# A change to a kernel

A Trainium2 kernel in raw Bass. Each change is traced through the code before it is run; then its result is given, and at the end why.

## The inputs

From the reference program:

~~~python
kernel_name = 'mk_gnn_ffn_d1_gnn_r8_3ebd99'
~~~

The reference program's inputs, by name, type and shape:

~~~text
x: float32 [6250, 256]
src: int32 [206250]
dst: int32 [206250]
edge_weight: float32 [206250]
L0_gnn_W6: float32 [256, 256]
L0_gnn_b6: float32 [256]
L0_gnn_W7: float32 [256, 256]
L0_gnn_b7: float32 [256]
L0_gnn_Wp: float32 [256, 256]
L0_gnn_bp: float32 [256]
L0_ffn_gamma: float32 [256]
L0_ffn_beta: float32 [256]
L0_ffn_Wr: float32 [256, 8]
L0_ffn_br: float32 [8]
L0_ffn_W1: float32 [8, 256, 512]
L0_ffn_b1: float32 [8, 512]
L0_ffn_W2: float32 [8, 512, 256]
L0_ffn_b2: float32 [8, 256]
~~~

## The kernel

This version passes the check below. Parts that the changes do not touch are left out, as marked.

~~~python
from contextlib import ExitStack
import concourse.bass as bass
from concourse import mybir
F32 = mybir.dt.float32
BF16 = mybir.dt.bfloat16
I32 = mybir.dt.int32
U32 = mybir.dt.uint32
ALU = mybir.AluOpType
ACT = mybir.ActivationFunctionType
AX_X = mybir.AxisListType.X
RMAX = bass.bass_isa.ReduceOp.max
P = 128
TG = 8
# ... lines 14 to 18 left out
GPI = 8
# ... lines 20 to 23 left out
PT = 2
# ... lines 25 to 27 left out
CHUNKS = 24
# ... lines 29 to 35 left out
MERGED_PAIRS = 10, 11
PAIR_SLOTS, PAIR_EVERY = 4, 3
# ... lines 38 to 44 stand in the diff
HUGE_EW = 2.0 ** 40
def ceil_div(a, b):
    return -(-a // b)
class Links:
    def __init__(self, eng, sem):
        self.eng, self.sem, self.base, self.n = eng, sem, 0, 0
    def at(self, base):
        self.base, self.n = base, 0
        return self
    def __call__(self, ins, wait=None):
        self.n += 1
        ins.then_inc(self.sem, 1)
        if wait:
            wait(self.eng, self.sem, self.base + self.n)
        else:
            self.eng.wait_ge(self.sem, self.base + self.n)
def gnn_moe_kernel(nc, A):
    x, src, dst, ew = A["x"], A["src"], A["dst"], A["edge_weight"]
    out = A["out"]
    N, D = A["n_nodes"], x.shape[1]
    E8 = src.shape[1]
    NG = A["n_groups"]
    NE = A["n_experts"]
    H = A["hidden"]
    KD = D // P
    HC = H // P
    NIT = E8 // (TG * GPI)
    FULL, REM = NG // GPI, NG % GPI
    NPAIR = ceil_div(N, PT * P)
    NB = NPAIR * PT
    XB_ALL = ceil_div(N, P)
# ... lines 76 to 84 left out
    L1_GROUPS = NG - G0
# ... lines 86 to 91 left out
    XB = NB // X_LOADS
    with ExitStack() as ctx:
        def sb(name, shape, dt=F32):
            return ctx.enter_context(nc.sbuf_tensor(name, shape, dt))
        def sem(name):
            return ctx.enter_context(nc.semaphore(name))
# ... lines 98 to 103 left out
        FILL, TRASH = NE * CAP, NE * CAP + P
        sorted_x = nc.dram_tensor("sorted_x", (TRASH + PT * P, PAY), F32, kind="Internal").ap()
        acc = nc.dram_tensor("acc", (NB * P, D), F32, kind="Internal").ap()
# ... lines 107 to 123 left out
        b6c, b7c, gac, bec = (cols[:, KD * i:KD * (i + 1)] for i in range(4))
        b1c = cols[:, 4 * KD:]
        iota_f = sb("iota_f", [P, P])
# ... lines 127 to 129 left out
        ident = sb("ident", [P, P])
        zrow = sb("zrow", [P, 2, PT, ROW])
        zr_all = sb("zr_all", [P, 2 * PT * D])
        zr = zr_all[:, :].rearrange("p (a t n) -> p a t n", a=2, t=PT)
        hT = sb("hT", [P, KD, PT * P])
        pay0 = sb("pay0", [P, PAY])
        tok_i = sb("tok_i", [P, NB], I32)
# ... lines 137 to 143 stand in the diff
        mv = sb("mv", [P, NB, 2])
        rv = sb("rv", [P, 4, NB])
# ... lines 146 to 161 left out
        OHG_W = TG * WIN // 2
# ... lines 163 to 172 left out
        o_xp = o_ohg + OHG_W
        o_a = o_xp + XP_W
        o_sc = o_a + A_W
        def area(first, words):
            return arena[:, first:first + words]
# ... lines 178 to 217 left out
        def taker(first, last):
            at = [first]
# ... lines 220 to 256 left out
        valid = l2(PT)
        trash = l2(PT)
# ... lines 259 to 264 stand in the diff
        hs = moe(2, HC, P)
        xe = moe(XB_RING, PAY)
        xeT = moe(2, KD, P)
        w_e = moe(2, 1)
        row_e = moe(XB_RING, 1).bitcast(I32)
        ye = moe(2, D)
        n_blk = moe(NE)
# ... lines 272 to 279 stand in the diff
        exp_i = moe(P).bitcast(I32)
        fill_i = moe(NE).bitcast(I32)
# ... lines 282 to 291 left out
        bank = [ctx.enter_context(nc.psum_tensor(f"bank{i}", [P, 512], F32)) for i in range(8)]
        def split(ap, a):
            return ap.rearrange("p (a n) -> p a n", a=a)
        ps_do = bank[2][:, 0:3 * NB]
        ps_xT = split(bank[4][:, :], KD)
        ps_feat = split(bank[5][:, :], PT)
        ps_b = [bank[i][:, 0:KEYS] for i in (3, 4)]
        ps_ap = bank[2][:, 0:ROW]
        ps_seg = bank[0][:, 0:ROW]
        ps_z = bank[1][0:GROWS, 0:ROW]
        ps_T = split(bank[6][:, :], KD)
# ... lines 303 to 315 stand in the diff
        zero_made, l2_consts_in = sem("zero_made"), sem("l2_consts_in")
        iota_made, dve_setup, src_made = sem("iota_made"), sem("dve_setup"), sem("src_made")
# ... lines 318 to 329 left out
        applied, zcd_ready, zd_stored, zk_in = (
            sems(n, 2) for n in ("applied", "zcd_ready", "zd_stored", "zk_in"))
        chunk_in = sems("chunk_in", 2)
        gathered = sems("gathered", RING)
        ohg_ready, s_ready, c_ready, seg_done = (sem(n) for n in ("ohg_ready", "s_ready", "c_ready", "seg_done"))
        zs_ready, z_mm, zc_ready = sem("zs_ready"), sem("z_mm"), sem("zc_ready")
        z_stored = sems("z_stored", 2)
        z_in = [sems(f"z_in{L}_", 2) for L in range(2)]
# ... lines 338 to 340 left out
        xb_in, proj_mm, ln_links, x1_ready, u_ready, z_ready, zT_mm, zT_ready = (
            sem(n) for n in ("xb_in", "proj_mm", "ln_links", "x1_ready", "u_ready", "z_ready", "zT_mm", "zT_ready"))
        lg_mm, router_links, delta_ready, tanh_ready, wf_ready, wT_mm, wT_ready = (
            sem(n) for n in ("lg_mm", "router_links", "delta_ready", "tanh_ready", "wf_ready", "wT_mm", "wT_ready"))
        b2_mm, acc_ready, acc_stored, place_links, placed, mask_links = (
            sem(n) for n in ("b2_mm", "acc_ready", "acc_stored", "place_links", "placed", "mask_links"))
        sent = sem("sent")
        w1_in, w2_in = sem("w1_in"), sem("w2_in")
        count_links, counted, pay0_made, filled = (
            sem(n) for n in ("count_links", "counted", "pay0_made", "filled"))
        xe_in = sems("xe_in", XB_RING)
        w1_made, w2_made, cols_made, b1_made = (sem(n) for n in ("w1_made", "w2_made", "cols_made", "b1_made"))
        xe_T, xe_ready, h_mm, gelu_done, y_mm, y_ready, y_added = (
            sem(n) for n in ("xe_T", "xe_ready", "h_mm", "gelu_done", "y_mm", "y_ready", "y_added"))
# ... lines 355 to 362 left out
        SETUP_DONE = 1
# ... lines 364 to 369 stand in the diff
            return ap.unsqueeze(1).broadcast_to([P, n, ap.shape[-1]])
        def bc_in(ap, n):
            return ap.unsqueeze(2).broadcast_to([P, ap.shape[-1], n])
        def tiles(ap, it, s):
            return ap[:, bass.ds(it * (GPI * TG) + s * TG, TG)]
        def pair_rows(t, b):
            return t[bass.ds(b * (PT * P), PT * P), :].rearrange("(t p) n -> p t n", p=P)
        PAIRS_FROM = STATS_FROM + X_LOADS
        ONES = 2 * (FULL - PAIRS_FROM) - NPAIR
        NORM_SLOT, XT_SLOT, PRODUCT_SLOT, FEAT_SLOT = (0, 3), (3, 6), (2, 5), (5, 7)
        assert 0 <= ONES
        def degree_iterations(eng, f, between=None):
# ... lines 382 to 389 left out
            def twos(it):
                first = it * 2 - (2 * PAIRS_FROM + ONES)
# ... lines 392 to 450 left out
        STARTS = pair_starts()
# ... lines 452 to 457 stand in the diff
            for n in range(SLOTS):
                c, j = n // 4, n % 4
                f(n, c if c < CHUNKS else None, j, n if n < L1_GROUPS else None, STAGES_AT[n])
# ... lines 461 to 463 left out
        def _(sp):
# ... lines 465 to 475 left out
            def zero_fill(L, first):
                sp.dma_start(zsum[L][first, :], zero_rows).then_inc(z_stored[L], 16)
# ... lines 478 to 481 left out
            end, bulk = E8 - 1, P - 16
# ... lines 483 to 491 left out
            for i, loads in enumerate(again):
                sp.wait_ge(f_norm, ceil_div((i + 1) * E8, PT * D))
                for t, a in loads:
                    sp.dma_start(t, a).then_inc(late_in, 16)
            for i in range(TABLE0_PARTS):
                first, last = i * XB, min((i + 1) * XB, XB_ALL)
# ... lines 498 to 500 left out
            def store_group(L, n):
# ... lines 502 to 505 left out
                sp.dma_start(zsum[L][bass.ds(base, GROWS), :], zc[:, m % 2]).then_inc(z_stored[L], 16)
            def chunk_base(c):
                return sp.value_load(bc_i[0:1, c:c + 1], min_val=0, max_val=ZROWS - 2 * P)
            def store_rows(L, c):
                base = chunk_base(c)
                sp.wait_ge(zcd_ready[L], c + 1)
                if c:
                    sp.wait_ge(zd_stored[L], 16 * c)
                sp.dma_start(zsum[L][bass.ds(base, P), :], zcd[:, c % 2]).then_inc(zd_stored[L], 16)
# ... lines 515 to 522 left out
            def load_pair(L, b, slot, turn, made):
                if made is not None:
                    sp.wait_ge(zr_made[L], made)
                sp.dma_start(zrow[:, slot], pair_rows(zsum[L], b)).then_inc(z_in[L][slot], 16)
            def load_early(b):
                if b == EARLY_PAIRS:
                    sp.wait_ge(zd_stored[0], 16 * CHUNKS)
# ... lines 530 to 532 left out
            def store_table(b):
# ... lines 534 to 536 left out
                else:
                    sp.dma_start(pair_rows(table[1], b), xp[:, bass.ds(b * PT, PT)]).then_inc(p_stored, 16)
            def load_l2_consts():
                for t, a in ((wp, A["Wp"]), (wr, A["Wr"])):
                    sp.dma_start(t, a.rearrange("(k p) n -> p k n", p=P)).then_inc(l2_consts_in, 16)
                for t, a in ((b2s, A["b2"]), (br_bc, A["br"].broadcast_to([P, NE])),
                             (bp_bc, A["bp"].broadcast_to([P, D]))):
                    sp.dma_start(t, a).then_inc(l2_consts_in, 16)
            def load_x(i, b):
                sp.wait_ge(x1_ready, i)
                sp.dma_start(xin, pair_rows(x, b)).then_inc(xb_in, 16)
# ... lines 548 to 553 stand in the diff
                for L in range(2):
                    for i in range(2):
                        zero_fill(L, bass.ds(base + i * P, P))
# ... lines 557 to 567 left out
                def merge_rows(L):
                    sp.wait_ge(zd_stored[L], 16 * (CHUNKS - 1))
                    sp.wait_ge(z_stored[L], 16 * (ZERO_FILLS[L] + LOOP_GROUPS))
                    last_base = chunk_base(CHUNKS - 1)
                    sp.dma_start(zk[:, :], zsum[L][bass.ds(last_base, P), :]).then_inc(zk_in[L], 16)
                merge_rows(0)
                load_early(0)
                for k in range(TAIL):
                    if k == TAIL_FROM:
                        store_rows(0, CHUNKS - 1)
                        sp.wait_ge(applied[0], SLICES * CHUNKS)
# ... lines 579 to 589 left out
                def layer2_slot(n, c, j, g, stages):
                    for i, b, s in stages:
# ... lines 592 to 595 left out
                        else:
                            sp.wait_ge(z_stored[1], 16 * (ZERO_FILLS[1] + min(n, L1_GROUPS)))
                            if b in MERGED_PAIRS:
                                sp.wait_ge(zd_stored[1], 16 * CHUNKS)
                        load_pair(1, b, i % 2, i // 2, i - 1 if i > 1 else None)
                        load_x(i, b)
                    if c is not None and c and j == 0:
                        store_rows(1, c - 1)
                        if c + 1 < CHUNKS:
                            load_chunk(c + 1)
                    if g is not None:
                        store_group(1, g)
# ... lines 608 to 613 stand in the diff
                layer2_slots(layer2_slot)
            with sp.Else():
                for L in range(2):
# ... lines 617 to 630 left out
                    with sp.Fori(0, NPASS) as w:
# ... lines 632 to 636 left out
                        sp.dma_start(zsum[L][bass.ds(w * WIN, WIN), :], zk[0:WIN, :]).then_inc(pass_stored, 16)
# ... lines 638 to 644 left out
                load_l2_consts()
                with sp.Fori(0, NPAIR) as b:
# ... lines 647 to 666 stand in the diff
                         acc[0:whole, :].rearrange("(a r) n -> a (r n)", a=PARTS_OUT)).then_inc(out_stored, 16)
            sp.dma_start(out[whole:N, :], acc[whole:N, :]).then_inc(out_stored, 16)
            sp.wait_ge(out_stored, 32)
        @block.gpsimd
        def _(pool):
# ... lines 672 to 677 left out
            def gathers(L, n):
                m = L * L1_GROUPS + n
                r = m % RING
                if m >= RING:
                    pool.wait_ge(seg_done, m - RING + 1)
                for j in range(TG):
                    col = (G0 + n) * TG + j
                    pool.indirect_dma_start(gat[:, r, j, :], None, table[L],
                                            bass.IndirectOffsetOnAxis(ap=src_i[:, col:col + 1], axis=0)
                                            ).then_inc(gathered[r], 16)
            def send(i, slot, q):
                wait_apart(pool, placed, i + 1)
                if q == 0 or not isinstance(i, int) or i == NPAIR - 1:
# ... lines 691 to 696 stand in the diff
                pool.wait_ge(table_in[0], 16 * TABLE0_PARTS)
# ... lines 698 to 709 stand in the diff
                    pool.wait_ge(src_in, 16)
                    def one(g):
                        wait_apart(pool, idx_in, (g + L * GALL) * 16 + 16)
                        for j in range(TG):
                            pool.indirect_dma_start(gat[:, 0, j, :], None, table[L],
                                                    bass.IndirectOffsetOnAxis(ap=idx[:, j:j + 1], axis=0)
                                                    ).then_inc(e_gathered, 16)
                    with pool.Fori(0, GALL) as g:
                        one(g)
# ... lines 719 to 731 stand in the diff
            dve.memset(zrow[:, 0, 0, :], 0.0).then_inc(zero_made, 1)
            dve.memset(zc[:], 0.0)
# ... lines 734 to 736 left out
            dve.memset(pay0[:, :], 0.0)
# ... lines 738 to 740 left out
            dve.tensor_copy(iota_f[:, :], iota_i)
            dve.tensor_copy(iota_b[:, :], iota_i)
            dve.tensor_copy(iota_key[:, 0:KEYS], key_i)
# ... lines 744 to 750 stand in the diff
            dve.tensor_copy(iota_rep, bc_in(iota_f[:, :], TI))
            dve.wait_ge(src_in, 16)
# ... lines 753 to 757 left out
            for i in range(2):
                dve.wait_ge(part_made, i + 1)
                dve.tensor_tensor(rest[i], w_sb[:, :] if i == 0 else rest[0], w3[:, i, :],
                                  ALU.subtract).then_inc(rest_made, 1)
# ... lines 762 to 941 left out
            def tile_offsets(t):
                _, values = nc.values_load_multi_w_load_instructions(
                    off_i[0:1, t:t + LOADED], [mybir.EngineType.DVE], min_val=0, max_val=P,
                    skip_runtime_bounds_check_because="off_i is clamped to 0..P where it is made")
# ... lines 946 to 1029 left out
            def mask_rows():
                link = Links(dve, mask_links)
                first = float((NPAIR - 1) * PT * P)
# ... lines 1033 to 1041 left out
            def places(i, b, slot):
                place.at(i * PLACE_STEPS)
                dve.wait_ge(wT_mm, i + 1)
                place(dve.tensor_tensor(pos, ps_rank[:, 0:PT], bc_mid(next_of[:, :], PT), ALU.add), wait_apart)
# ... lines 1046 to 1051 left out
            def first_output(i):
                dve.wait_ge(b2_mm, i + 1)
                dve.tensor_tensor(xs, x1, ps_b2, ALU.add).then_inc(acc_ready, 1)
# ... lines 1055 to 1064 left out
            def layer2_slot(n, c, j, g, stages):
                if n + 1 < L1_GROUPS:
# ... lines 1067 to 1094 stand in the diff
                dve.tensor_copy(w1_e[:, j % 2].rearrange("p k h -> p (k h)"),
                                w1_sb[:, bass.ds(e, 1)].rearrange("p a n -> p (a n)")).then_inc(w1_made, 1)
                if j > 1:
                    dve.wait_ge(gelu_done, j - 1)
                dve.tensor_copy(b1_e[:, j % 2], b1c[:, bass.ds(e * HC, HC)]).then_inc(b1_made, 1)
                if j > 1:
                    dve.wait_ge(y_mm, j - 1)
                dve.tensor_copy(w2_e[:, j % 2].rearrange("p c n -> p (c n)"),
                                w2_sb[:, bass.ds(e, 1)].rearrange("p a n -> p (a n)")).then_inc(w2_made, 1)
                dve.wait_ge(xe_in[j % XB_RING], 16 * (j // XB_RING) + 16)
                if j > 1:
                    dve.wait_ge(y_ready, j - 1)
                dve.tensor_copy(w_e[:, j % 2], xe[:, j % XB_RING, bass.ds(e + D, 1)])
# ... lines 1108 to 1123 stand in the diff
                dve.memset(wbase, -float(WIN)).then_inc(pass_moved, 1)
                def before(w):
                    wait_apart(dve, pass_moved, w + M0 + 1)
                    dve.tensor_scalar(wbase, wbase, float(WIN), None, ALU.add).then_inc(pass_moved, 1)
# ... lines 1128 to 1140 left out
                def sums(g, n):
# ... lines 1142 to 1144 left out
                    link(dve.tensor_scalar(relw, tiles_of(rel, g), wbase[:, 0:1], None, ALU.subtract), wait_apart)
                    link(dve.tensor_tensor(oh_s, bc_mid(iota_f[:, 0:WIN], TG), bc_in(relw, WIN), ALU.is_equal),
                         wait_apart)
                    link(dve.tensor_tensor(prod, oh_s, bc_mid(di_bc, TG), ALU.mult), wait_apart)
                    link(dve.tensor_reduce(col8[:, 0], prod, AX_X, ALU.add), wait_apart)
                    link(dve.tensor_tensor(col8[:, 1], col8[:, 0], gat[:, 0, :, D], ALU.mult), wait_apart)
                    dve.tensor_scalar(col8[:, 2], gat[:, 0, :, D], 0.5, None, ALU.max).then_inc(e_t, 1)
                    wait_apart(dve, e_root, n + 1)
                    link(dve.reciprocal(col8[:, 5], col8[:, 3]), wait_apart)
                    link(dve.tensor_tensor(col8[:, 5], col8[:, 5], col8[:, 4], ALU.mult), wait_apart)
                    link(dve.tensor_tensor(col8[:, 5], col8[:, 5], tiles_of(w_sb, g), ALU.mult), wait_apart)
                    dve.tensor_tensor(s_mat[:, 1], oh_s, bc_in(col8[:, 5], WIN), ALU.mult).then_inc(e_s, 1)
                def after(w):
# ... lines 1158 to 1160 left out
                    dve.memset(zk[0:WIN, D:ROW], 1.0).then_inc(pass_out, 1)
                all_passes(dve, L, (degrees, sums), before, degrees_done, after)
            bad = flag(dve)
            with dve.If(bad < 1):
# ... lines 1165 to 1180 left out
                def merge_rows(L):
                    dve.wait_ge(applied[L], SLICES * CHUNKS)
                    dve.wait_ge(zk_in[L], 16)
                    dve.wait_ge(zd_stored[L], 16 * (CHUNKS - 2))
                    dve.tensor_tensor(zcd[:, (CHUNKS - 1) % 2], ps_ap, zk[:, :], ALU.add).then_inc(zcd_ready[L], 1)
                def tail_pair(b):
                    scale_pair(0, b, b, b % 2, b // 2, b - 1 if b > 1 else None, True)
                for k in range(TAIL):
# ... lines 1189 to 1191 left out
                    if k and n < L1_GROUPS:
                        next_matrix(0, n)
                    for b in TAIL_PAIRS[k]:
                        tail_pair(b)
                for b in range(LATE_PAIR, NPAIR):
# ... lines 1197 to 1202 stand in the diff
                                  bc_in(tmin_f.rearrange("p (q t) -> p q t", t=TQ)[:, :, 0], TQ),
                                  ALU.add).then_inc(late_used, 1)
# ... lines 1205 to 1211 left out
                with dve.Fori(0, NPAIR - 1) as b:
                    for s in range(PAIR_SLOTS):
# ... lines 1214 to 1221 stand in the diff
                r, n = s % RING, it * GPI + s
                act.wait_ge(deg_free, n + 1)
                for j in range(ACT_TILES):
                    last = act.activation(oh_lo[:, r, j // TI, :, j % TI], iota_f[:, :], ACT.Square, scale=-1.0,
                                          bias=src_lo_f[:, bass.ds(it * (GPI * TG) + s * TG + j, 1)])
# ... lines 1227 to 1229 left out
                act.activation(both, both, ACT.Relu, scale=-2.0, bias=1.0).then_inc(act_lo_ready, 1)
            def feature_copies(b, stage):
# ... lines 1232 to 1235 left out
                else:
                    act.wait_ge(f_mm, b + 1)
                    nt = blocks_of(b)
                    act.copy(xp[:, bass.ds(b * PT, nt), 0:D], ps_feat[:, 0:nt]).then_inc(f_feat, 1)
            def copy_sums(L, n):
                m = L * L1_GROUPS + n
                act.wait_ge(seg_done, m + 1)
                act.copy(zs[:, :], ps_seg).then_inc(zs_ready, 1)
            def copy_rows(L, n):
# ... lines 1245 to 1247 left out
                act.copy(zc[:, m % 2], ps_z).then_inc(zc_ready, 1)
# ... lines 1249 to 1281 left out
            def pair_out(b):
                act.wait_ge(p_mm, b + 1)
                for t in range(blocks_of(b)):
                    at = bass.ds(b * PT + t, 1)
# ... lines 1286 to 1292 left out
            def features_T(i):
                act.wait_ge(zT_mm, i + 1)
                act.wait_ge(lg_mm, i)
                for k in range(KD):
                    last = act.activation(xT[:, k], ps_zT[:, k], ACT.Identity, bias=bec[:, k:k + 1],
                                          scale=gac[:, k:k + 1])
                last.then_inc(zT_ready, 1)
            def half_tanh(i):
                act.wait_ge(delta_ready, i + 1)
                act.activation(dlt[:, 1, :], dlt[:, 0, :], ACT.Tanh, scale=0.5).then_inc(tanh_ready, 1)
# ... lines 1303 to 1313 left out
            def layer2_slot(n, c, j, g, stages):
                if j == 0 and 0 < n <= 4 * (CHUNKS - 1):
# ... lines 1316 to 1325 stand in the diff
                    if s == 2:
                        half_tanh(i)
            def block_T(j):
                act.wait_ge(xe_T, j + 1)
                if j > 1:
                    act.wait_ge(h_mm, j - 1)
                for k in range(KD):
                    last = act.activation(xeT[:, j % 2, k], ps_xe[j % 2][:, k], ACT.Identity, bias=bec[:, k:k + 1],
                                          scale=gac[:, k:k + 1])
                last.then_inc(xe_ready, 1)
            def block_gelu(j):
                act.wait_ge(h_mm, j + 1)
                act.wait_ge(b1_made, j + 1)
                if j > 1:
                    act.wait_ge(y_mm, j - 1)
                for c in range(HC):
                    last = act.activation(hs[:, j % 2, c], ps_h[j % 2][:, c], ACT.Gelu, bias=b1_e[:, j % 2, c:c + 1])
                last.then_inc(gelu_done, 1)
            def block_out(j):
                act.wait_ge(y_mm, j + 1)
                act.wait_ge(cols_made, j + 1)
# ... lines 1347 to 1352 stand in the diff
                    act.dma_start(adj[:, c].rearrange("p h w -> p (h w)"), chunks[c * P:(c + 1) * P, :]
                                  ).then_inc(chunk_in[c], 16)
            def load_experts():
                act.wait_ge(applied[1], SLICES * CHUNKS)
                load_weights()
            def load_weights():
                for e in range(NE):
                    act.dma_start(w1_sb[:, e], A["W1"][:, e * KD * H:(e + 1) * KD * H]).then_inc(w1_in, 16)
                    act.dma_start(w2_sb[:, e], A["W2"][:, e * HC * D:(e + 1) * HC * D]).then_inc(w2_in, 16)
# ... lines 1362 to 1385 left out
            with act.If(bad < 1):
# ... lines 1387 to 1403 left out
                for k in range(TAIL):
                    n = LOOP_GROUPS + k
                    copy_sums(0, n)
                    if k == TAIL_FROM:
                        act.wait_ge(applied[0], SLICES * CHUNKS)
# ... lines 1409 to 1416 left out
            with act.Else():
# ... lines 1418 to 1437 left out
                with act.Fori(0, NPAIR) as b:
                    for s in range(PAIR_SLOTS):
# ... lines 1440 to 1452 stand in the diff
            def out_degrees(it, s):
# ... lines 1454 to 1485 left out
            def apply_step(L, c, step):
                if step == 0 and c:
                    pe.wait_ge(zcd_ready[L], c)
# ... lines 1489 to 1494 left out
            def sums(L, n):
# ... lines 1496 to 1499 left out
                pe.wait_ge(zs_ready, m)
# ... lines 1501 to 1504 left out
                last.then_inc(seg_done, 1)
            def combine(L, n):
                m = L * L1_GROUPS + n
                pe.wait_ge(zs_ready, m + 1)
                pe.wait_ge(c_ready, m + 1)
                pe.wait_ge(zc_ready, m)
# ... lines 1511 to 1514 left out
            def pair_T(L, b, slot):
                pe.wait_ge(zr_made[L], b + 1)
                pe.wait_ge(h_ready[L], b)
                for t in range(PT):
                    for k in range(KD):
                        last = pe.transpose(ps_T[:, k, t * P:(t + 1) * P], zr[:, slot, t, k * P:(k + 1) * P],
                                            ident[:, :])
                last.then_inc(T_mm[L], 1)
            def project(b, L, weights, to):
                pe.wait_ge(h_ready[L], b + 1)
# ... lines 1525 to 1531 stand in the diff
                                         stop=(k == KD - 1))
# ... lines 1533 to 1553 left out
            def ranks(i, slot):
# ... lines 1555 to 1561 left out
                for t in range(PT):
                    last = pe.transpose(ps_wT[:, t], zx[:, slot, t, D:D + NE], ident[:, :])
# ... lines 1564 to 1570 stand in the diff
            def stage_first(i, slot, s):
                if s == 0:
                    pair_T(1, i, slot)
                if s == 2:
                    normed_T(i, slot)
                if s == 3:
                    ranks(i, slot)
            def stage_last(i, s):
                if s == 0:
                    project(i, 1, wp, ps_proj)
                if s == 2:
                    logits(i)
# ... lines 1583 to 1588 stand in the diff
                if j == 0 and c is not None:
# ... lines 1590 to 1592 left out
                for i, _, s in stages[:1]:
                    stage_first(i, i % 2, s)
                if g is not None:
# ... lines 1596 to 1598 left out
                for i, _, s in stages[:1]:
# ... lines 1600 to 1605 stand in the diff
                if j > 1:
                    pe.wait_ge(xe_ready, j - 1)
                for k in range(KD):
                    last = pe.transpose(ps_xe[j % 2][:, k], xe[:, j % XB_RING, k * P:(k + 1) * P], ident[:, :])
                last.then_inc(xe_T, 1)
            def block_up(j):
                pe.wait_ge(w1_made, j + 1)
                pe.wait_ge(xe_ready, j + 1)
                if j > 1:
                    pe.wait_ge(gelu_done, j - 1)
                for c in range(HC):
                    for k in range(KD):
                        last = pe.matmul(ps_h[j % 2][:, c], w1_e[:, j % 2, k, c * P:(c + 1) * P], xeT[:, j % 2, k],
                                         start=(k == 0), stop=(k == KD - 1))
                last.then_inc(h_mm, 1)
            def block_down(j):
                pe.wait_ge(w2_made, j + 1)
                pe.wait_ge(gelu_done, j + 1)
                if j > 1:
                    pe.wait_ge(y_ready, j - 1)
# ... lines 1626 to 1631 stand in the diff
            zeros = zrow[:, 0, 0, 0:3 * NB]
            pe.matmul(ps_do, ident[:, :], zeros, start=True, stop=False).then_inc(deg_free, RING)
# ... lines 1634 to 1644 left out
            pe.matmul(ps_do, ident[:, :], zeros, start=False, stop=True).then_inc(do_closed, 1)
# ... lines 1646 to 1677 left out
            with pe.Else():
# ... lines 1679 to 1704 left out
                pe.wait_ge(l2_consts_in, 16 * N_L2)
                with pe.Fori(0, NPAIR) as b:
# ... lines 1707 to 1719 stand in the diff
    import concourse.bacc as bacc
# ... lines 1721 to 1724 left out
    ne, _, h = a["L0_ffn_W1"].shape
# ... lines 1726 to 1753 left out
    aps.update(n_nodes=n, n_groups=n_groups, n_experts=ne, hidden=h)
# ... lines 1755 to 1757 left out
~~~

## The check

Each version is built for the chip and then run in the instruction-level simulator with its race detector on. The run must end, and the outputs must be finite and agree with the reference within bounds. A version can fail by a data race, a semaphore race, a deadlock, NaN or inf, wrong values, a read of memory that it has not written, or a refusal by the build. The simulator fills memory that was never written with NaN and refuses most reads of bytes that still belong to an earlier tile.

## Change 1, to the kernel above

~~~diff
--- before.py
+++ after.py
@@ -38,7 +38,7 @@
 CAP = 6400
 PAY = 265
 XB_RING = 3
-BLOCKS = 105
+BLOCKS, LATE_PAIRS, PER_SLOT, FILL_FROM = 105, 2, 2, 40
 SEND_LAG = 5
 PARTS_OUT = 16
 TINY_EW = 2.0 ** -15
@@ -137,7 +137,6 @@
         tok = sb("tok", [P, NB])
         tri = sb("tri", [P, P], BF16)
         ones_b = sb("ones_b", [P, P], BF16)
-        first_of = sb("first_of", [P, NE])
         next_of = sb("next_of", [P, NE])
         st6 = sb("st6", [P, XB, 6])
         mv_load = sb("mv_load", [P, XB, 2])
@@ -259,6 +258,7 @@
         moe = taker(o_xp, o_sc)
         w1_sb = moe(NE, KD * H)
         w2_sb = moe(NE, HC * D)
+        o_w1e = o_xp + NE * (KD * H + HC * D)
         w1_e = moe(2, KD, H)
         w2_e = moe(2, HC, D)
         b1_e = moe(2, HC)
@@ -272,8 +272,8 @@
         n_blk_i = moe(NE).bitcast(I32)
         ends = moe(NE)
         jump = moe(NE)
-        passed, jumps = (w1_e[:, i].rearrange("p k h -> p (k h)").rearrange("p (e j) -> p e j", e=NE)
-                         for i in range(2))
+        taken = moe(NE)
+        list_from = moe(NE + 1)
         first_f = moe(P)
         exp_f = moe(P)
         first_i = moe(P).bitcast(I32)
@@ -303,13 +303,13 @@
         ps_f = split(bank[7][:, :], PT)
         ps_proj = split(bank[3][:, :], PT)
         ps_zT = split(bank[4][:, :], KD)
-        ps_b2 = split(bank[5][:, :], PT)
+        ps_b2 = split(bank[3][:, :], PT)
         ps_lg = split(bank[7][:, 0:PT * NE], PT)
         ps_wT = split(bank[7][0:NE, P:(1 + PT) * P], PT)
         ps_rank = split(bank[4][:, 0:(PT + 1) * NE], PT + 1)
-        ps_xe = [split(bank[6 + i][:, 0:KD * P], KD) for i in range(2)]
-        ps_h = [split(bank[2 + i][:, :], HC) for i in range(2)]
-        ps_y = [bank[4 + i][:, 0:D] for i in range(2)]
+        ps_xe = [split(bank[0][:, i * KD * P:(i + 1) * KD * P], KD) for i in range(2)]
+        ps_h = [split(bank[i][:, :], HC) for i in (2, 5)]
+        ps_y = [bank[1][:, i * D:(i + 1) * D] for i in range(2)]
         ps_win = bank[5][:, 0:WIN]
         ps_pass = bank[0][0:WIN, 0:ROW]
         src_in, w_in, x_in, consts_in, late_in = (sem(n) for n in ("src_in", "w_in", "x_in", "consts_in", "late_in"))
@@ -364,6 +364,7 @@
         TAIL_FILLS = 3
         ZERO_FILLS = (TAIL_FILLS + 2, TAIL_FILLS + 2)
         LOADED = 10
+        WHOLE_STEPS = 24
         TABLE0_PARTS = X_LOADS
         block = ctx.enter_context(nc.Block())
         def bc_mid(ap, n):
@@ -452,6 +453,13 @@
         SLOTS = STARTS[-1][0] + PAIR_SLOTS
         STAGES_AT = [[(i, b, n - slot) for i, (slot, b) in enumerate(STARTS) if 0 <= n - slot < PAIR_SLOTS]
                      for n in range(SLOTS)]
+        WHOLE = ceil_div((NPAIR - LATE_PAIRS) * PT * P * 2 - NE * (P - 1), P)
+        FRONT = PER_SLOT * (SLOTS - L1_GROUPS)
+        LISTED_AT = STARTS[NPAIR - LATE_PAIRS - 1][0] + PAIR_SLOTS - 1
+        assert STARTS[-1][1] == NPAIR - 1 and LISTED_AT + 2 * SEND_LAG - PAIR_SLOTS - 2 < L1_GROUPS + 1
+        assert 4 * CHUNKS < LISTED_AT and FRONT + XB_RING < FILL_FROM and FILL_FROM + NE < WHOLE
+        def blocks_at(n):
+            return range(PER_SLOT * (n - L1_GROUPS), PER_SLOT * (n - L1_GROUPS + 1)) if n >= L1_GROUPS else range(0)
         SENDS_AT = [[(i, n - slot - SEND_LAG) for i, (slot, b) in enumerate(STARTS) if n - slot - SEND_LAG in (0, 1)]
                     for n in range(SLOTS + SEND_LAG)]
         def layer2_slots(f):
@@ -548,6 +556,17 @@
             def store_acc(i, b):
                 sp.wait_ge(acc_ready, i + 1)
                 sp.dma_start(pair_rows(acc, b), xs).then_inc(acc_stored, 16)
+            def load_block(j):
+                first = sp.value_load(first_i[0:1, j:j + 1], min_val=0, max_val=FILL)
+                if j >= XB_RING:
+                    sp.wait_ge(xe_T, j - XB_RING + 1)
+                    sp.wait_ge(cols_made, j - XB_RING + 1)
+                sp.dma_start(xe[:, j % XB_RING], sorted_x[bass.ds(first, P), :]).then_inc(xe_in[j % XB_RING], 16)
+            def first_blocks():
+                sp.wait_ge(counted, 1)
+                sp.wait_ge(sent, 16 * 2 * PT * (NPAIR - LATE_PAIRS))
+                for j in range(XB_RING):
+                    load_block(j)
             bad = flag(sp)
             with sp.If(bad < 1):
                 base = chunk_base(CHUNKS - 1)
@@ -608,6 +627,10 @@
                     if n == 4 * CHUNKS - 1:
                         merge_rows(1)
                         store_rows(1, CHUNKS - 1)
+                    if n == L1_GROUPS:
+                        first_blocks()
+                    for j in blocks_at(n):
+                        load_block(j + XB_RING)
                     for i, b, s in stages:
                         if s == PAIR_SLOTS - 1:
                             store_acc(i, b)
@@ -647,20 +670,21 @@
                     load_pair(1, b, 0, b, b)
                     load_x(b, b)
                     store_acc(b, b)
-            sp.wait_ge(sent, 16 * 2 * PT * NPAIR)
-            sp.wait_ge(pay0_made, 1)
-            sp.dma_start(sorted_x[FILL:FILL + P, :], pay0[:, :]).then_inc(filled, 16)
-            sp.wait_ge(counted, 1)
-            for e in range(NE):
-                end = sp.value_load(fill_i[0:1, e:e + 1], min_val=0, max_val=FILL)
-                sp.dma_start(sorted_x[bass.ds(end, P), :], pay0[:, :]).then_inc(filled, 16)
-            sp.wait_ge(filled, 16 * (1 + NE))
-            for j in range(BLOCKS):
-                first = sp.value_load(first_i[0:1, j:j + 1], min_val=0, max_val=FILL)
-                if j >= XB_RING:
-                    sp.wait_ge(xe_T, j - XB_RING + 1)
-                    sp.wait_ge(cols_made, j - XB_RING + 1)
-                sp.dma_start(xe[:, j % XB_RING], sorted_x[bass.ds(first, P), :]).then_inc(xe_in[j % XB_RING], 16)
+                first_blocks()
+                for j in range(FRONT):
+                    load_block(j + XB_RING)
+            for j in range(FRONT + XB_RING, BLOCKS):
+                if j == FILL_FROM:
+                    sp.wait_ge(sent, 16 * 2 * PT * NPAIR)
+                    sp.wait_ge(pay0_made, 1)
+                    sp.wait_ge(counted, 2)
+                    sp.dma_start(sorted_x[FILL:FILL + P, :], pay0[:, :]).then_inc(filled, 16)
+                if FILL_FROM <= j < FILL_FROM + NE:
+                    end = sp.value_load(fill_i[0:1, j - FILL_FROM:j - FILL_FROM + 1], min_val=0, max_val=FILL)
+                    sp.dma_start(sorted_x[bass.ds(end, P), :], pay0[:, :]).then_inc(filled, 16)
+                if j == WHOLE:
+                    sp.wait_ge(filled, 16 * (1 + NE))
+                load_block(j)
             sp.wait_ge(y_added, 16 * BLOCKS)
             whole = N // PARTS_OUT * PARTS_OUT
             sp.dma_start(out[0:whole, :].rearrange("(a r) n -> a (r n)", a=PARTS_OUT),
@@ -691,6 +715,14 @@
                     wait_apart(pool, sent, (i * (2 * PT) + q) * 16)
                 pool.indirect_dma_start(sorted_x, bass.IndirectOffsetOnAxis(
                     ap=idx_i[:, slot, q // 2, q % 2:q % 2 + 1], axis=0), zx[:, slot, q // 2, :], None).then_inc(sent, 16)
+            def add_block(j):
+                if j in (0, WHOLE):
+                    pool.wait_ge(acc_stored, 16 * (NPAIR if j else NPAIR - LATE_PAIRS))
+                pool.wait_ge(y_ready, j + 1)
+                if j:
+                    pool.wait_ge(y_added, 16 * j)
+                pool.indirect_dma_start(acc, bass.IndirectOffsetOnAxis(ap=row_e[:, j % XB_RING], axis=0),
+                                        ye[:, j % 2], None, compute_op=ALU.add).then_inc(y_added, 16)
             bad = flag(pool)
             with pool.If(bad < 1):
                 pool.wait_ge(src_in, 16)
@@ -698,12 +730,18 @@
                 for n in range(L1_GROUPS):
                     gathers(0, n)
                 pool.wait_ge(p_stored, 16 * NPAIR)
-                for n in range(SLOTS + SEND_LAG):
-                    if n < L1_GROUPS:
-                        gathers(1, n)
+                for n in range(L1_GROUPS):
+                    gathers(1, n)
                     for i, half in SENDS_AT[n]:
                         for q in range(half * PT, half * PT + PT):
                             send(i, i % 2, q)
+                for n in range(L1_GROUPS, SLOTS):
+                    for j in blocks_at(n):
+                        add_block(j)
+                    for i, _, s in STAGES_AT[n]:
+                        if s == PAIR_SLOTS - 1:
+                            for q in range(2 * PT):
+                                send(i, i % 2, q)
             with pool.Else():
                 for L in range(2):
                     pool.wait_ge(do_in_table, 16 * (L + 1))
@@ -719,13 +757,10 @@
                 with pool.Fori(0, NPAIR) as b:
                     for q in range(2 * PT):
                         send(b, 0, q)
-            pool.wait_ge(acc_stored, 16 * NPAIR)
-            for j in range(BLOCKS):
-                pool.wait_ge(y_ready, j + 1)
-                if j:
-                    pool.wait_ge(y_added, 16 * j)
-                pool.indirect_dma_start(acc, bass.IndirectOffsetOnAxis(ap=row_e[:, j % XB_RING], axis=0),
-                                        ye[:, j % 2], None, compute_op=ALU.add).then_inc(y_added, 16)
+                for j in range(FRONT):
+                    add_block(j)
+            for j in range(FRONT, BLOCKS):
+                add_block(j)
         @block.vector
         def _(dve):
             step = Links(dve, dve_setup)
@@ -744,7 +779,6 @@
             step(dve.tensor_copy(row_f[:, :], row_i))
             dve.tensor_copy(tok[:, :], tok_i[:, :])
             dve.tensor_scalar(next_of[:, :], iota_f[:, 0:NE], float(CAP), None, ALU.mult)
-            dve.tensor_scalar(first_of[:, :], iota_f[:, 0:NE], float(CAP), None, ALU.mult)
             dve.tensor_scalar(tri[:, :], iota_f[:, :], row_f[:, 0:1], None, ALU.is_gt)
             dve.tensor_scalar(pay0[:, PAY - 1:PAY], row_f[:, :], float(N), None, ALU.add).then_inc(pay0_made, 1)
             step(dve.tensor_scalar(ident[:, :], iota_f[:, :], row_f[:, 0:1], None, ALU.is_equal))
@@ -1067,28 +1101,55 @@
                     next_matrix(1, n + 1)
                 if n == 4 * CHUNKS:
                     merge_rows(1)
+                if n == L1_GROUPS:
+                    weights_ready()
+                if n >= L1_GROUPS:
+                    experts(blocks_at(n))
                 for i, b, s in stages:
                     pair_stage(i, b, s, i % 2, i // 2, i - 1 if i > 1 else None)
-            def block_table():
-                link = Links(dve, count_links)
-                dve.tensor_copy(fill_i, next_of[:, :])
-                link(dve.tensor_tensor(n_blk, next_of[:, :], first_of[:, :], ALU.subtract))
-                link(dve.tensor_scalar(n_blk, n_blk, float(P - 1), None, ALU.add))
+                if n == LISTED_AT:
+                    list_whole()
+            def block_table(first, n, scratch, link):
+                whole = first == 0
+                passed, jumps = (area(scratch[i], NE * n).rearrange("p (e j) -> p e j", e=NE) for i in range(2))
+                at = iota_f[:, 0:n]
+                if whole:
+                    link(dve.tensor_scalar(list_from, iota_f[:, 0:NE + 1], float(CAP), None, ALU.mult))
+                else:
+                    dve.tensor_copy(fill_i, next_of[:, :])
+                link(dve.tensor_tensor(n_blk, next_of[:, :], list_from[:, 0:NE], ALU.subtract))
+                if not whole:
+                    link(dve.tensor_scalar(n_blk, n_blk, float(P - 1), None, ALU.add))
                 link(dve.tensor_copy(n_blk_i, n_blk))
                 link(dve.tensor_single_scalar(n_blk_i, n_blk_i, 7, op=ALU.logical_shift_right))
                 link(dve.tensor_copy(n_blk, n_blk_i))
-                dve.tensor_scalar(jump, n_blk, float(-P), float(CAP), ALU.mult, ALU.add)
+                link(dve.scalar_tensor_tensor(out=jump, in0=n_blk, scalar=-float(P), in1=list_from[:, 0:NE],
+                                              op0=ALU.mult, op1=ALU.subtract))
+                dve.tensor_tensor(jump, jump, list_from[:, 1:NE + 1], ALU.add)
                 link(dve.tensor_copy(ends, n_blk))
                 for e in range(1, NE):
                     link(dve.tensor_tensor(ends[:, e:e + 1], ends[:, e - 1:e], n_blk[:, e:e + 1], ALU.add))
-                link(dve.tensor_tensor(passed, bc_mid(iota_f[:, :], NE), bc_in(ends, P), ALU.is_ge))
-                link(dve.tensor_tensor(jumps, passed, bc_in(jump, P), ALU.mult))
-                link(dve.tensor_reduce(exp_f, passed.rearrange("p e j -> p j e"), AX_X, ALU.add))
-                link(dve.tensor_reduce(first_f, jumps.rearrange("p e j -> p j e"), AX_X, ALU.add))
-                link(dve.scalar_tensor_tensor(out=first_f, in0=iota_f[:, :], scalar=float(P), in1=first_f, op0=ALU.mult,
-                                              op1=ALU.add))
-                dve.tensor_scalar(exp_i, exp_f, float(NE - 1), None, ALU.min)
-                dve.tensor_scalar(first_i, first_f, float(FILL), None, ALU.min).then_inc(counted, 1)
+                link(dve.tensor_tensor(passed, bc_mid(at, NE), bc_in(ends, n), ALU.is_ge))
+                link(dve.tensor_tensor(jumps, passed, bc_in(jump, n), ALU.mult))
+                link(dve.tensor_reduce(exp_f[:, 0:n], passed.rearrange("p e j -> p j e"), AX_X, ALU.add))
+                link(dve.tensor_reduce(first_f[:, 0:n], jumps.rearrange("p e j -> p j e"), AX_X, ALU.add))
+                link(dve.scalar_tensor_tensor(out=first_f[:, 0:n], in0=at, scalar=float(P), in1=first_f[:, 0:n],
+                                              op0=ALU.mult, op1=ALU.add))
+                link(dve.tensor_scalar(first_f[:, 0:n], first_f[:, 0:n], list_from[:, 0:1], None, ALU.add))
+                dve.tensor_scalar(exp_i[:, first:first + n], exp_f[:, 0:n], float(NE - 1), None, ALU.min)
+                dve.tensor_scalar(first_i[:, first:first + n], first_f[:, 0:n], float(FILL), None, ALU.min
+                                  ).then_inc(counted, 1)
+                if whole:
+                    link(dve.scalar_tensor_tensor(out=taken, in0=ends, scalar=-1.0, in1=n_blk, op0=ALU.mult, op1=ALU.add))
+                    link(dve.tensor_scalar(taken, taken, float(n), 0.0, ALU.add, ALU.max))
+                    link(dve.tensor_tensor(taken, taken, n_blk, ALU.min))
+                    link(dve.scalar_tensor_tensor(out=list_from[:, 0:NE], in0=taken, scalar=float(P),
+                                                  in1=list_from[:, 0:NE], op0=ALU.mult, op1=ALU.add))
+                    assert link.n == WHOLE_STEPS, link.n
+            def list_whole():
+                block_table(0, WHOLE, (o_w1e, o_w1e + NE * P), Links(dve, count_links))
+            def list_rest():
+                block_table(WHOLE, BLOCKS - WHOLE, (0, NE * P), Links(dve, count_links).at(WHOLE_STEPS))
             def block_weights(j, e):
                 if j > 1:
                     dve.wait_ge(h_mm, j - 1)
@@ -1108,16 +1169,20 @@
                 if j >= XB_RING:
                     dve.wait_ge(y_added, 16 * (j - XB_RING + 1))
                 dve.tensor_copy(row_e[:, j % XB_RING], xe[:, j % XB_RING, PAY - 1:PAY]).then_inc(cols_made, 1)
-            def experts():
+            def experts_of(blocks):
+                _, of = nc.values_load_multi_w_load_instructions(
+                    exp_i[0:1, blocks[0]:blocks[-1] + 1], [mybir.EngineType.DVE], min_val=0, max_val=NE - 1,
+                    skip_runtime_bounds_check_because="exp_i is clamped to 0..7 where it is made")
+                return of
+            def weights_ready():
                 dve.wait_ge(counted, 1)
                 dve.wait_ge(w1_in, 16 * NE)
                 dve.wait_ge(w2_in, 16 * NE)
-                for j in range(BLOCKS):
-                    if j % LOADED == 0:
-                        _, of = nc.values_load_multi_w_load_instructions(
-                            exp_i[0:1, j:min(j + LOADED, BLOCKS)], [mybir.EngineType.DVE], min_val=0, max_val=NE - 1,
-                            skip_runtime_bounds_check_because="exp_i is clamped to 0..7 where it is made")
-                    block_weights(j, of[j % LOADED])
+            def experts(blocks):
+                for j in blocks:
+                    if (j - blocks[0]) % LOADED == 0:
+                        of = experts_of(blocks[j - blocks[0]:][:LOADED])
+                    block_weights(j, of[(j - blocks[0]) % LOADED])
             def slow_layer(L):
                 first, link, E_STEPS = Links(dve, slow_first), Links(dve, slow_links), 8
                 W0, M0 = L * NPASS, L * (NPASS + 1)
@@ -1197,6 +1262,7 @@
                     tail_pair(b)
                 next_matrix(1, 0)
                 layer2_slots(layer2_slot)
+                dve.wait_ge(seg_done, 2 * L1_GROUPS)
             with dve.Else():
                 dve.tensor_tensor(rel[:, :].rearrange("p (q t) -> p q t", t=TQ),
                                   rel[:, :].rearrange("p (q t) -> p q t", t=TQ),
@@ -1214,8 +1280,12 @@
                         pair_stage(b, b, s, 0, b, b)
                 for s in range(PAIR_SLOTS):
                     pair_stage(NPAIR - 1, NPAIR - 1, s, 0, NPAIR - 1, NPAIR - 1)
-            block_table()
-            experts()
+                list_whole()
+                weights_ready()
+                experts(range(FRONT))
+            list_rest()
+            dve.wait_ge(counted, 2)
+            experts(range(FRONT, BLOCKS))
         @block.scalar
         def _(act):
             def act_one_hots(it, s):
@@ -1316,10 +1386,17 @@
                     copy_chunk(1, n // 4 - 1)
                 if n == 4 * CHUNKS:
                     load_experts()
+                js = blocks_at(n)
+                if n == L1_GROUPS:
+                    block_T(0)
+                if js:
+                    block_step(js[0])
                 if g is not None:
                     copy_sums(1, g)
                 for i, _, s in stages:
                     stage_of(i, s)
+                for j in js[1:]:
+                    block_step(j)
                 if g is not None:
                     copy_rows(1, g)
                 for i, _, s in stages:
@@ -1347,6 +1424,12 @@
                 if j > 1:
                     act.wait_ge(y_added, 16 * (j - 1))
                 act.activation(ye[:, j % 2], ps_y[j % 2], ACT.Copy, scale=w_e[:, j % 2]).then_inc(y_ready, 1)
+            def block_step(j):
+                if j + 1 < BLOCKS:
+                    block_T(j + 1)
+                block_gelu(j)
+                if j:
+                    block_out(j - 1)
             def load_chunks():
                 act.wait_ge(chunk_stored, 16 * CHUNKS)
                 for c in range(2):
@@ -1440,13 +1523,11 @@
                         stage_of(b, s)
                         if s == 2:
                             half_tanh(b)
-            block_T(0)
-            for j in range(BLOCKS):
-                if j + 1 < BLOCKS:
-                    block_T(j + 1)
-                block_gelu(j)
-                if j:
-                    block_out(j - 1)
+                block_T(0)
+                for j in range(FRONT):
+                    block_step(j)
+            for j in range(FRONT, BLOCKS):
+                block_step(j)
             block_out(BLOCKS - 1)
         @block.tensor
         def _(pe):
@@ -1525,7 +1606,7 @@
                 if L == 0:
                     pe.wait_ge(p_out, b)
                 else:
-                    pe.wait_ge(x1_ready, b)
+                    pe.wait_ge(acc_ready, b)
                 for t in range(PT):
                     for k in range(KD):
                         last = pe.matmul(to[:, t], hT[:, k, t * P:(t + 1) * P], weights[:, k], start=(k == 0),
@@ -1564,7 +1645,7 @@
                 last.then_inc(wT_mm, 1)
             def second_bias(i):
                 pe.wait_ge(wT_ready, i + 1)
-                pe.wait_ge(acc_ready, i)
+                pe.wait_ge(x1_ready, i + 1)
                 for t in range(PT):
                     last = pe.matmul(ps_b2[:, t], wT[:, t], b2s, start=True, stop=True)
                 last.then_inc(b2_mm, 1)
@@ -1583,6 +1664,8 @@
                 if s == 3:
                     second_bias(i)
             def layer2_slot(n, c, j, g, stages):
+                if n >= L1_GROUPS:
+                    return tail_slot(n, stages)
                 steps = range(SLOT_STEPS[j], SLOT_STEPS[j + 1]) if c is not None else range(0)
                 if g is not None:
                     sums(1, g)
@@ -1600,6 +1683,22 @@
                     stage_last(i, s)
                 for i, _, s in stages[1:]:
                     stage_first(i, i % 2, s)
+                    stage_last(i, s)
+            def tail_slot(n, stages):
+                first, second = blocks_at(n)
+                if n == L1_GROUPS:
+                    pe.wait_ge(zs_ready, 2 * L1_GROUPS)
+                    pe.wait_ge(zc_ready, 2 * L1_GROUPS)
+                    pe.wait_ge(zcd_ready[1], CHUNKS)
+                    block_T(0)
+                block_step(first)
+                for i, _, s in stages[:-1]:
+                    stage_first(i, i % 2, s)
+                    stage_last(i, s)
+                for i, _, s in stages[-1:]:
+                    stage_first(i, i % 2, s)
+                block_step(second)
+                for i, _, s in stages[-1:]:
                     stage_last(i, s)
             def block_T(j):
                 pe.wait_ge(xe_in[j % XB_RING], 16 * (j // XB_RING) + 16)
@@ -1626,6 +1725,12 @@
                 for c in range(HC):
                     last = pe.matmul(ps_y[j % 2], hs[:, j % 2, c], w2_e[:, j % 2, c], start=(c == 0), stop=(c == HC - 1))
                 last.then_inc(y_mm, 1)
+            def block_step(j):
+                if j + 1 < BLOCKS:
+                    block_T(j + 1)
+                block_up(j)
+                if j:
+                    block_down(j - 1)
             pe.wait_ge(consts_in, 16 * N_CONSTS)
             pe.wait_ge(dve_setup, 2)
             pe.wait_ge(zero_made, 1)
@@ -1707,13 +1812,11 @@
                     for s in range(PAIR_SLOTS):
                         stage_first(b, 0, s)
                         stage_last(b, s)
-            block_T(0)
-            for j in range(BLOCKS):
-                if j + 1 < BLOCKS:
-                    block_T(j + 1)
-                block_up(j)
-                if j:
-                    block_down(j - 1)
+                block_T(0)
+                for j in range(FRONT):
+                    block_step(j)
+            for j in range(FRONT, BLOCKS):
+                block_step(j)
             block_down(BLOCKS - 1)
 def kernel(**inputs):
     import numpy as np
~~~

### Trace

1. The hunks, in order.
- New constants `LATE_PAIRS`=2, `PER_SLOT`=2, `FILL_FROM`=40; `first_of` removed; `o_w1e`, `taken`, `list_from` added; `passed`/`jumps` move to arena scratch.
- PSUM: `ps_b2` goes to bank 3 (shared with `ps_proj`); both `ps_xe` slots to bank 0; `ps_h` to banks 2 and 5; both `ps_y` slots to bank 1.
- `WHOLE`, `FRONT`, `LISTED_AT`, `blocks_at`, two asserts.
- SP: `load_block` and `first_blocks` run inside the layer-2 slots; the fills move to j=40..47; the wait on `filled` moves to j=`WHOLE`.
- Pool: `add_block` in the tail slots; the tail sends are issued at stage 3.
- DVE: `block_table` runs twice (`counted` 1 and 2); `experts` runs on ranges; new wait on `seg_done`.
- ACT and PE: `block_step` interleaved in the tail; PE `tail_slot`; waits swapped in `project` and `second_bias`.

2. Shapes. `split(bank[4][:, :], KD)` feeds transposes of PT*P=256 columns, so 512/KD=256, KD=2 and D=256. `ps_h` is a whole bank split by HC with 128 columns per chunk, so HC=4. `ps_xe[0]` is bank 0 columns 0:256 and `ps_xe[1]` is columns 256:512. `ps_y[0]` is bank 1 columns 0:256 and `ps_y[1]` is columns 256:512. Each matmul output fits its bank. Both slots of each pair now lie in one bank on all 128 partitions; before, `bank[6 + i]` and `bank[4 + i]` gave each slot its own bank.

3. Bank 3: can the projection and the second bias meet? `project(i)` waits `acc_ready >= i`, which `first_output(i-1)` raises after reading `ps_b2`. `second_bias(i)` waits `x1_ready >= i+1`, the semaphore the old `project` used to free `ps_proj`. On DVE, `first_output(i)` waits `b2_mm >= i+1`. The accesses alternate, closed by those two waits. The DVE reader of `ps_proj` is left out.

4. Banks 0, 1 and 2 handed over from `ps_seg`, `ps_ap` and `ps_z`. `tail_slot` waits `zs_ready >= 2*L1_GROUPS` (last ACT copy of `ps_seg`), `zc_ready >= 2*L1_GROUPS` (last copy of `ps_z`) and `zcd_ready[1] >= CHUNKS` (last read of `ps_ap`, bank 2, now `ps_h[0]`). These three lines cover the first block writes.

5. Bank 0 between the two slots: is ACT's read of one half ordered with PE's write of the other?
- PE order: `block_T(0)`, then `block_step(0)` = `block_T(1)`, `block_up(0)`.
- PE `block_T(0)` waits `xe_in[0] >= 16`, writes columns 0:256, raises `xe_T` to 1.
- ACT `block_T(0)` waits `xe_T >= 1` and reads columns 0:256 with two activations.
- PE `block_T(1)` waits `xe_in[1] >= 16`. Its `xe_ready` wait sits under `if j > 1`, so j=1 has none. It writes columns 256:512 of bank 0.
- `first_blocks` issues loads 0, 1 and 2 back to back with no wait, since `j >= XB_RING` is false. `xe_in[1]` therefore depends on nothing ACT does.
- PE's first wait on ACT's read is in `block_up(0)`, `xe_ready >= 1`, which comes after `block_T(1)` in program order.
One line of PE `block_T` between the two printed waits is left out; the diff does not alter it, and a wait on `xe_ready >= j` there would make the printed `j - 1` wait idle.
So PE's transposes into bank 0 columns 256:512 and ACT's reads of columns 0:256 have no semaphore between them. The Trainium skill, page "PSUM — Partial Sum Buffer", states that two engines on one bank and quadrant collide even at disjoint columns, and that guarding goes by bank, not by address. This is a bank conflict on the very first block.

6. Middle trips. PE step j: `block_T(j+1)` waits `xe_ready >= j`, that is ACT's `block_T(j-1)`. But `block_up(j-1)`, earlier on PE, waited only `xe_ready >= j` as well. ACT's `block_T(j)` raises `xe_ready` to j+1, first awaited in `block_up(j)`, after `block_T(j+1)`. For j=50: PE writes `ps_xe[1]` (block 51) having seen `xe_ready >= 50`, while ACT may be reading `ps_xe[0]` (block 50). None of these waits orders the pair on any trip up to j=103; step 104 issues no transpose.

7. Bank 1. PE `block_down(j)` waits `y_ready >= j-1`, which is `block_out(j-2)`, the same slot. ACT `block_out(j-1)` reads the other half of bank 1 after `y_mm >= j`. On ACT, step j is `block_T(j+1)`, `block_gelu(j)`, `block_out(j-1)`. PE `block_down(j)` waits `gelu_done >= j+1`, raised by `block_gelu(j)`, which precedes `block_out(j-1)` on ACT. In PE step j+1, `block_down(j)` follows `block_up(j+1)`, which waits `xe_ready >= j+2`, raised by `block_T(j+1)`, also before `block_out(j-1)`; and `block_T(j+2)` waits `xe_ready >= j+1`. None of these covers `block_out(j-1)`. So `block_down(1)` writing columns 256:512 can overlap `block_out(0)` reading columns 0:256: a second conflict, met one step later.

8. Banks 2 and 5. `block_up(j)` waits `gelu_done >= j-1`, the reader of its own bank; the other slot is another bank. Bank 5 lost `ps_b2` in step 3, and stages use banks 3, 4, 6 and 7. This closes.

9. `WHOLE_STEPS`. Links with `whole` true: `list_from` 1, `n_blk` 1, copy/shift/copy 3, `jump` 1, `ends` 1, prefix sums 7 (NE=8 by "clamped to 0..7"), `passed`, `jumps`, two reduces, the `first_f` pair 6, `taken` group 4. The total is 1+1+3+1+1+7+6+4 = 24, equal to the constant. The unlinked add into `jump` is followed by the linked `ends` copy and seven more links before `jumps` reads it.

10. Scratch. `list_whole` writes at `o_w1e`, the `w1_e` area, 1024 words per slot, needing 8*WHOLE words each. `block_weights` writes `w1_e` only after `weights_ready` waits `counted >= 1`. `list_rest` writes arena words 0 onward after `seg_done >= 2*L1_GROUPS`; the layout of that area is left out. `list_from` is written first in `list_whole`, on both branches, before `list_rest` reads it.

11. DRAM. `first_blocks` waits `sent >= 16*4*(NPAIR-2)`, and `send` chains on `sent`, so the count is exact. Whole blocks read rows counted by `next_of` at `LISTED_AT`, after stage 3 of pair NPAIR-3; late pairs scatter to later rows. `add_block(0)` waits `acc_stored >= 16*(NPAIR-2)` while the late pairs still store `acc`; early blocks address only rows of earlier pairs. In the Else branch `list_whole` runs after all pairs, so its blocks may hold late-pair tokens, a possible gap off the normal path. How the detector bounds an indirect DMA is not shown. The partial blocks wait `filled >= 16*9` at j=`WHOLE`.

12. Hang and asserts. The values behind `SLOTS` and `L1_GROUPS` are left out, so neither the two asserts nor a cycle among `sent`, `placed` and `y_added` in the tail can be computed. Pool's tail order, adds of slot n then the sends of stage 3, follows DVE's `placed` of the same slot and shows no printed cycle.

13. Weighing. The bank 0 conflict of steps 5 and 6 rests on printed lines, is unordered on every schedule and arises at blocks 0 and 1. The bank 1 conflict follows it. Possible DRAM overlaps, a hang or a failed assert rest on unseen values. The forecast is a data race, a PSUM bank conflict between PE's `block_T(1)` and ACT's `block_T(0)`.

Verdict before the run: it fails with a data race (chance of passing: 14 in 100).

### Result

The version failed with a data race.

~~~text
PsumBankConflict: PSUM bank conflict (core 0): PE WRITE(bank0) and the earlier Activation READ(bank0) both use PSUM bank 0, partitions 0-31, and nothing orders them: the earlier instruction is Activation instruction #2976 and engine PE is only synchronized with Activation instructions through #2974.
Prior Instruction I-42028 : ACT Activation out=[dt.float32@arena_set+32327:[[39315, 128], [1, 128]]] in=[dt.float32@bank0_set+128:[[512, 128], [1, 128]], dt.float32@cols_set+7:[[40, 128], [1, 1]], dt.float32@cols_set+5:[[40, 128], [1, 1]], 0] func=ActivationFunctionType.Identity  update:S[xe_ready]++1
Current Instruction I-56062 :  PE Matmult wait:S[xe_in1]>=16 out=[dt.float32@bank0_set+256:[[512, 128], [1, 128]]] in=[dt.float32@ident_set:[[128, 128], [1, 128]], dt.float32@arena_set+31669:[[39315, 128], [1, 128]]] start_tensor_calc=True stop_tensor_calc=True is_transpose=True tile_size=(128, 128) tile_position=(0, 0) 
~~~

## Trying a fix

Step 5 found it: ACT `block_T(0)` reads `bank0_set+128`, its second activation, #2976, while PE `block_T(1)`, marked by `xe_in1`>=16, writes `bank0_set+256` knowing ACT only through #2974. Steps 6 and 7 give the later trips and bank 1. Waits must cover the other slot too.

~~~diff
--- before.py
+++ after.py
@@ -1703,6 +1703,6 @@
             def block_T(j):
                 pe.wait_ge(xe_in[j % XB_RING], 16 * (j // XB_RING) + 16)
-                if j > 1:
-                    pe.wait_ge(xe_ready, j - 1)
+                if j:
+                    pe.wait_ge(xe_ready, j)
                 for k in range(KD):
                     last = pe.transpose(ps_xe[j % 2][:, k], xe[:, j % XB_RING, k * P:(k + 1) * P], ident[:, :])
@@ -1721,6 +1721,6 @@
                 pe.wait_ge(w2_made, j + 1)
                 pe.wait_ge(gelu_done, j + 1)
-                if j > 1:
-                    pe.wait_ge(y_ready, j - 1)
+                if j:
+                    pe.wait_ge(y_ready, j)
                 for c in range(HC):
                     last = pe.matmul(ps_y[j % 2], hs[:, j % 2, c], w2_e[:, j % 2, c], start=(c == 0), stop=(c == HC - 1))
~~~

`block_T(j)` now follows ACT's read of block j-1, and `block_down(j)` follows `block_out(j-1)`, so banks 0 and 1 alternate. The `xe_ready` count is the one `block_up(j-1)` awaits next, so it adds no cycle. The `y_ready` wait brings `y_added` and `cols_made` in, but only for earlier blocks that Pool and DVE reach without this matmul. What remains is a hidden second fault in the tail's DRAM traffic or left-out lines; a pass is likelier than not. Chance of passing: 73 in 100.

The patched version passed the check.

The pass bears out the pair of waits and shows no fault left under the check; the patched version was not run on a chip. It cures the fault: block order now covers both halves of banks 0 and 1. Given up is any overlap of `block_T(j+1)` with ACT's `block_T(j)`, and of `block_down(j)` with `block_out(j-1)`. Neither hunk ran alone, so the need for the `y_ready` hunk rests on the code.

## Why change 1 failed

The rule is in the Trainium skill, page "PSUM — Partial Sum Buffer": two engines on one bank and quadrant must be ordered, whatever the columns. The same `j - 1` waits stood in the passing kernel, where `bank[6 + i]` and `bank[4 + i]` gave each slot its own bank.

On a chip, harm comes when the accesses overlap: that page reports `PSUM_COLLISION`, status 1004 and wrong data for the colliding reader (not run).

The trace in hindsight. Step 5 decided it, naming the pair in the message. The four side remarks that follow are false, and none changes the forecast. Step 5 says that `xe_in[1]` depends on nothing ACT does. It does depend on earlier ACT work: `first_blocks` waits for `sent`, Pool issues those sends after layer-2 gathers that wait for `seg_done`, and PE's `sums` waits for ACT's `zs_ready` before it raises `seg_done`. What holds is that it does not depend on ACT's `block_T(0)`. Step 5 says a line of PE `block_T` between the two waits is left out. None is: the hunk that ends with the `xe_in` wait reaches line 1605 of the old file, and `if j > 1:` is the next printed line, 1606. Step 7 says the bank 1 conflict is met one step later, but `block_down(1)` stands in PE's `block_step(2)`, two steps after the `block_T(1)` of `block_step(0)`. Step 9 counts seven links after the `ends` copy before `jumps` reads `jump`; there are eight, with the link on `passed`.

Step 7's bank 1 conflict was never reported, as bank 0 failed first; the patched version does not have it, since `block_down` waits `y_ready >= j`. Steps 3, 10 and 12 rested on left-out lines. The patched version leaves those places alone and passes, so the asserts hold, and the tail hang and the DRAM overlaps of step 11 do not arise in the simulator on these inputs. Whether the Else branch ran is not shown.

To carry over. When a change packs two double-buffered PSUM slots into one bank and quadrant, recheck the writer's wait: `j - 1` covers only the reader of the same slot, and the reader of the other slot (`j`) must now be ordered too, starting with trip 1.
